# A change to a kernel

A Trainium2 kernel in raw Bass. Each change is traced through the code before it is run; then its result is given, and at the end why.

## The inputs

From the reference program:

~~~python
kernel_name = 'mk_prb_d1_jaxref_r4_a5c8c1'
~~~

The reference program's inputs, by name, type and shape:

~~~text
L0_attn_x: float32 [8, 1024, 256]
L0_attn_Wq: float32 [256, 1024]
L0_attn_bq: float32 [1024]
L0_attn_Wkv: float32 [256, 256]
L0_attn_bkv: float32 [256]
L0_attn_Wo: float32 [1024, 256]
L0_ffn_W_r: float32 [256, 256]
L0_ffn_W_k: float32 [256, 256]
L0_ffn_W_v: float32 [256, 256]
L0_ffn_mu_r: float32 [256]
L0_ffn_mu_k: float32 [256]
~~~

## The kernel

This version passes the check below. Parts that the changes do not touch are left out, as marked.

~~~python
import concourse.bass as bass
from concourse import mybir
from contextlib import ExitStack
B, T, E = 8, 1024, 256
H, D = 8, 128
P = 128
CT = E // P
CHUNK = 256
TPC = CHUNK // P
# ... lines 10 to 45 stand in the diff
    G_BANK[u] = (k + 1) % 3
G_ORDER = [(0, u) for it in range(LEAD, STEPS) for u in FILL[it]]
for lead in range(LEAD):
    G_ORDER += [(0, u) for u in FILL[STEPS + lead]] + [(1, u) for u in FILL[lead]]
G_FIRST = [(None, u) for u in START] + [(0, u) for lead in range(LEAD) for u in FILL[lead]]
def used_before(order, k):
    bank = G_BANK.get(order[k][1], 0)
    for back in range(1, len(order)):
        if G_BANK.get(order[k - back][1], 0) == bank:
            return k - back, order[k - back]
    return None
def t_banks(s):
    n = s // H + 1
# ... lines 59 to 64 stand in the diff
    x_v = x_d.rearrange("b (c t p) e -> (b c) p t e", t=TPC, p=P)
    out_v = out_d.rearrange("b (n p) e -> (b n) p e", p=P)
    with ExitStack() as ctx:
        def sb(name, shape, dt=F):
            return ctx.enter_context(nc.sbuf_tensor(name, shape, dt))
        def pb(name, shape):
            return ctx.enter_context(nc.psum_tensor(name, shape, F))
        def sem(name):
            return ctx.enter_context(nc.semaphore(name))
        wq = [sb(f"wq{i}", [P, CT, H * D], R) for i in range(2)]
        wkv = [sb(f"wkv{i}", [P, CT, 2 * D], R) for i in range(2)]
        wo = [sb(f"wo{i}", [P, H, E], R) for i in range(2)]
        wr = [sb(f"wr{i}", [P, CT, E], R) for i in range(2)]
        wk = [sb(f"wk{i}", [P, CT, E], R) for i in range(2)]
        wv = [sb(f"wv{i}", [P, CT, E], R) for i in range(2)]
        bq = sb("bq", [P, H])
        mu = sb("mu", [P, 4])
        omu = sb("omu", [P, 4])
        bkv = sb("bkv", [P, 2 * D])
# ... lines 84 to 94 stand in the diff
        vare = sb("vare", [P, TPC])
# ... lines 96 to 102 stand in the diff
        ka = sb("ka", [P, CT, CHUNK])
        kh = [sb(f"kh{i}", [P, CT, CHUNK], R) for i in range(2)]
        gate = sb("gate", [P, TPC, E])
        X = sb("X", [P, XBUF, T])
        bias = sb("bias", [P, XBUF])
        total = sb("total", [P, XBUF])
        rec = sb("rec", [P, XBUF])
        pt = [sb(f"pt{i}", [P, 2, NT, 2 * P], R) for i in range(2)]
        ot = [sb(f"ot{i}", [P, H, P], R) for i in range(2)]
        pS = [pb(f"pS{i}", [P, 2, 512]) for i in range(2)]
        pT = [pb(f"pT{i}", [P, 512]) for i in range(2)]
        pO = pb("pO", [P, 512])
        pG = pb("pG", [P, 512])
        x_loaded = [sem(f"x_loaded{c}") for c in range(NC)]
        mu_loaded = sem("mu_loaded")
        k_terms_loaded = sem("k_terms_loaded")
        q_terms_loaded = sem("q_terms_loaded")
        omu_ready = sem("omu_ready")
        NAMES = ("wkv", "wq0", "wq1", "wk", "wr", "wv", "wo0", "wo1")
        w_loaded = {name: sem(f"{name}_loaded") for name in NAMES}
# ... lines 123 to 128 stand in the diff
        var_ready = sem("var_ready")
        rstd_ready = sem("rstd_ready")
        xn_ready = sem("xn_ready")
        xnt_ready = sem("xnt_ready")
        xnt_zero = sem("xnt_zero")
        xt_ready = sem("xt_ready")
        kv_ready = sem("kv_ready")
        kt_hi = sem("kt_hi")
        kt_ready = sem("kt_ready")
        v_hi = sem("v_hi")
        v_ready = sem("v_ready")
        q_sum = sem("q_sum")
        q_hi = sem("q_hi")
        q_ready = sem("q_ready")
# ... lines 143 to 156 left out
        masked = sem("masked")
        exp_done = sem("exp_done")
        rec_ready = sem("rec_ready")
        normed = sem("normed")
        t_filled = sem("t_filled")
        t_hi = sem("t_hi")
        t_lo = sem("t_lo")
        pv_done = sem("pv_done")
        o_hi = sem("o_hi")
        o_lo = sem("o_lo")
        dve_passed = sem("dve_passed")
        pool_passed = sem("pool_passed")
        STAGE = {"wq0": X[:, 0:CT, 0:H * D // 2],
                 "wq1": X[:, 0:CT, H * D // 2:H * D],
                 "wkv": X[:, 2, 0:CT * 2 * D].rearrange("p (t n) -> p t n", t=CT),
                 "wk": X[:, 3, 0:CT * E].rearrange("p (t n) -> p t n", t=CT),
                 "wr": X[:, 2:2 + CT, T - E:T],
                 "wv": gate[:, :, :],
                 "wo0": X[:, 0:H // 2, E:2 * E],
                 "wo1": X[:, 0:H // 2, 2 * E:3 * E]}
        W = {"wq0": [w[:, :, 0:H * D // 2] for w in wq], "wq1": [w[:, :, H * D // 2:H * D] for w in wq],
             "wkv": wkv, "wk": wk, "wr": wr, "wv": wv,
             "wo0": [w[:, 0:H // 2, :] for w in wo], "wo1": [w[:, H // 2:H, :] for w in wo]}
        LATE = {1: ("wr", slice(0, CT)), 2: ("wv", slice(0, CT)),
                3: ("wo0", slice(0, 2)), 4: ("wo0", slice(2, 4)), 5: ("wo1", slice(0, 2)), 6: ("wo1", slice(2, 4))}
        def chunk_no(b, c):
            return 0 if b is None else b * NC + c
        def g_bank(*u):
            k = G_BANK.get(u, 0)
            return pS[k - 1][:, 1, :] if k else pG[:, :]
        block = ctx.enter_context(nc.Block())
        @block.sync
        def _(sp):
            sp.dma_start(xtok[:, 0, :, :], x_v[0, :, :, :]).then_inc(x_loaded[0], 16)
            def load(name, src):
                sp.dma_start(STAGE[name], src.rearrange("(t p) n -> p t n", p=P)).then_inc(w_loaded[name], 16)
            load("wkv", wkv_d)
            load("wq0", wq_d[:, 0:H * D // 2])
            sp.dma_start(kpos[:, :, :], petok_d.rearrange("(n p) d -> p n d", p=P)).then_inc(k_terms_loaded, 16)
            load("wk", wk_d)
            load("wq1", wq_d[:, H * D // 2:H * D])
# ... lines 198 to 204 left out
            for i, name in enumerate(("wo0", "wo1")):
                sp.dma_start(STAGE[name], wo_v[:, i * H // 2:(i + 1) * H // 2, :]).then_inc(w_loaded[name], 16)
            def store(b, c, t):
                sp.wait_ge(out_ready, b * NT + c * TPC + t + 1)
                sp.dma_start(out_v[bass.ds(b * NT + c * TPC + t, 1), :, :].rearrange("a p e -> (a p) e"),
                             xtok[:, c, t, :]).then_inc(stored[c], 16)
            with sp.Fori(0, B) as b:
                for c in range(NC):
                    for t in range(TPC):
                        store(b, c, t)
                    sp.wait_ge(stored[c], (b + 1) * (16 * TPC))
# ... lines 216 to 218 left out
            for c in range(NC):
                sp.wait_ge(stored[c], 16 * TPC * B)
                sp.wait_ge(x_loaded[c], 16 * (B + 1))
        @block.gpsimd
        def _(pool):
            nc.gpsimd.memset(ident[:, :], 0.0).then_inc(consts, 1)
            nc.gpsimd.memset(half[:, :], -0.5).then_inc(consts, 1)
            nc.gpsimd.memset(mask[:, :], 0.0).then_inc(consts, 1)
# ... lines 227 to 235 stand in the diff
            def split_xt(n, slot):
                pool.wait_ge(xnt_ready, n + 1)
                nc.gpsimd.tensor_tensor(xt[1][:, slot, :, :], xnt[:, slot, :, 1:CHUNK + 1],
                                        xt[0][:, slot, :, :].bitcast(F), ALU.subtract).then_inc(xt_ready, 1)
# ... lines 240 to 263 stand in the diff
                    if kind == "Q":
# ... lines 265 to 281 stand in the diff
                        split_xt(chunk_no(b, c), c % 2)
                    elif kind == "KV" and c < NC:
                        split_v(chunk_no(b, c), c)
                    elif kind == "Q":
                        split_q(chunk_no(b, c), c % 2, p, 0)
            inv_std(0)
            split_xt(0, 0)
            pool.wait_ge(k_terms_loaded, 32)
            nc.gpsimd.tensor_tensor(kpos[:, :, :], kpos[:, :, :],
                                    bkv[:, 0:D].rearrange("p (a n) -> p a n", a=1).broadcast_to((P, NT, D)),
# ... lines 292 to 298 stand in the diff
                turn(0, it)
            with pool.Fori(0, B) as b:
                for it in range(LEAD, STEPS):
                    turn(b, it)
                for it in range(LEAD):
                    turn(b, STEPS + it)
                    turn(b + 1, it)
        @block.scalar
        def _(act):
# ... lines 308 to 311 left out
            def weight_hi(name, tiles):
                act.wait_ge(w_loaded[name], 16)
                nc.scalar.copy(W[name][0][:, tiles, :], STAGE[name][:, tiles, :]).then_inc(w_hi[name], 1)
            def xt_out(b, c):
                n = chunk_no(b, c)
                slot = c % 2
                act.wait_ge(filled["XT"], n + 1)
                g = g_bank("XT", c, 0).rearrange("p (t n) -> p t n", t=CT)
                if c % NC:
                    nc.scalar.copy(xnt[:, slot, :, 0:1], xnt[:, 1 - slot, :, CHUNK:CHUNK + 1])
                nc.scalar.copy(xt[0][:, slot, :, :], g)
                nc.scalar.copy(xnt[:, slot, :, 1:CHUNK + 1], g).then_inc(xnt_ready, 1)
            def kt_out(b, c):
                act.wait_ge(filled["KT"], chunk_no(b, c) + 1)
                k0 = (c % NC) * CHUNK
                nc.scalar.activation(kt[0][:, k0:k0 + CHUNK], g_bank("KT", c, 0)[:, 0:CHUNK], ACT.Copy, scale=-1.0
                                     ).then_inc(kt_hi, 1)
# ... lines 329 to 338 stand in the diff
                for t in range(CT):
                    m = (1 - which) * CT + t
                    nc.scalar.activation(mix[:, t, :], xnt[:, slot, t, 0:CHUNK], ACT.Copy,
                                         scale=omu[:, m:m + 1]).then_inc(prev_ready, 1)
            def mix_out(n, which):
# ... lines 344 to 358 stand in the diff
                    for m, (k, nk) in enumerate(t_banks(s)):
                        u = T_FIRST[s] + m
                        act.wait_ge(t_filled, b * T_BODY + u + 1)
# ... lines 362 to 374 stand in the diff
                    elif kind == "KT":
                        if c == NC:
                            act.wait_ge(s_filled, (b + 1) * STEPS)
                        kt_out(b, c)
                    elif kind == "KV" and c < NC:
                        v_out(b, c)
                    elif kind == "FK":
                        act.wait_ge(filled["FK"], b * NC + c + 1)
# ... lines 383 to 386 left out
                    elif kind == "FR":
                        act.wait_ge(filled["FR"], b * NC + c + 1)
                        nc.scalar.activation(gate[:, :, :], g_bank(kind, c, p).rearrange("p (t n) -> p t n", t=TPC),
                                             ACT.Tanh, scale=0.5).then_inc(tanh_ready, 1)
                    elif kind == "Q":
                        q_out(b, c, p)
                c, i = it // PER, it % PER
                if it < STEPS:
                    if i == 0:
                        mix_before(chunk_no(b, c), c % 2, 1)
                    if i == MIX_AT - 1:
                        act.wait_ge(xnt_ready, chunk_no(b, c + 1) + 1)
                        if c == NC - 1:
                            act.wait_ge(xnt_zero, b + 2)
# ... lines 401 to 413 stand in the diff
            xt_out(None, 0)
            act.wait_ge(xnt_ready, 1)
            act.wait_ge(xnt_zero, 1)
            act.wait_ge(omu_ready, 1)
            mix_before(0, 0, 0)
            weight_hi("wq0", slice(0, CT))
            weight_hi("wq1", slice(0, CT))
            kt_out(None, 0)
# ... lines 422 to 428 stand in the diff
                if it in LATE:
                    weight_hi(*LATE[it])
            with act.Fori(0, B) as b:
                for it in range(LEAD, STEPS):
                    turn(b, it)
                for it in range(LEAD):
# ... lines 435 to 437 left out
        def _(dve):
            def norm_stats(n, slot, b):
                dve.wait_ge(x_loaded[slot], 16 if b is None else 16 * ((b + 1) if slot else (b + 2)))
                for t in range(TPC):
                    nc.vector.bn_stats(stats[:, t, :], xtok[:, slot, t, :]).then_inc(bn_done, 1)
                dve.wait_ge(bn_done, n * 2 * TPC + TPC)
                dve.sem_inc(dve_passed, 1)
                for t in range(TPC):
                    nc.vector.bn_aggr(mv[:, t, :], stats[:, t, :]).then_inc(bn_done, 1)
                dve.wait_ge(bn_done, n * 2 * TPC + 2 * TPC)
                nc.vector.tensor_scalar_add(vare[:, :], mv[:, :, 1], EPS).then_inc(var_ready, 1)
            def norm_apply(n, slot):
                dve.wait_ge(rstd_ready, n + 1)
                for t in range(TPC):
                    nc.vector.tensor_scalar(xn[:, t, :], xtok[:, slot, t, :], mv[:, t, 0:1], rstd[:, t:t + 1],
                                            ALU.subtract, ALU.mult).then_inc(xn_ready, 1)
            def kv_out(b, c):
                n = chunk_no(b, c)
# ... lines 456 to 464 stand in the diff
                dve.wait_ge(kt_hi, chunk_no(b, c) + 1)
                k0 = (c % NC) * CHUNK
                nc.vector.scalar_tensor_tensor(kt[1][:, k0:k0 + CHUNK], g_bank("KT", c, 0)[:, 0:CHUNK], -1.0,
                                               kt[0][:, k0:k0 + CHUNK].bitcast(F), ALU.mult, ALU.subtract
                                               ).then_inc(kt_ready, 1)
            def q_out(b, c, p):
                n = chunk_no(b, c)
                dve.wait_ge(filled["Q"], chunk_no(b, c) * PAIRS + p + 1)
                if b is not None or p > 1:
                    dve.wait_ge(q_ready, 2 * (n * PAIRS + p - 1))
                t0 = (c % NC) * CHUNK
                for i in range(2):
                    h = 2 * p + i
                    nc.vector.scalar_tensor_tensor(qtmp[:, p % 2, i, :],
                                                   g_bank("Q", c, p)[:, i * CHUNK:(i + 1) * CHUNK], bq[:, h:h + 1],
                                                   pet[:, t0:t0 + CHUNK], ALU.add, ALU.add).then_inc(q_sum, 1)
            def token_mix(n, slot, which):
                n = 2 * n + which
                x_now = xnt[:, slot, :, 1:CHUNK + 1]
                dve.wait_ge(prev_ready, n * CT + CT)
                for t in range(CT):
                    m = (1 - which) * CT + t
                    nc.vector.scalar_tensor_tensor(mix[:, t, :], x_now[:, t, :], mu[:, m:m + 1], mix[:, t, :],
                                                   ALU.mult, ALU.add).then_inc(mix_ready, 1)
# ... lines 489 to 491 left out
            def weight_lo(name, tiles, done=1):
                dve.wait_ge(w_hi[name], done)
                nc.vector.tensor_tensor(W[name][1][:, tiles, :], STAGE[name][:, tiles, :],
                                        W[name][0][:, tiles, :].bitcast(F), ALU.subtract).then_inc(w_lo[name], 1)
            weight_lo("wkv", slice(0, CT))
            dve.wait_ge(mu_loaded, 16)
            nc.vector.tensor_scalar(omu[:, :], mu[:, :], -1.0, 1.0, ALU.mult, ALU.add).then_inc(omu_ready, 1)
            weight_lo("wq0", slice(0, CT))
            weight_lo("wq1", slice(0, CT))
            dve.wait_ge(kpos_ready, 1)
            kv_out(None, 0)
            token_mix(0, 0, 0)
            kt_out(None, 0)
            dve.wait_ge(q_terms_loaded, 32)
            q_out(None, 0, 0)
# ... lines 507 to 523 stand in the diff
                    for m, (k, nk) in enumerate(t_banks(s)):
                        u = T_FIRST[s] + m
                        dve.wait_ge(t_hi, b * T_BODY + u + 1)
                        nc.vector.tensor_tensor(pt[1][:, (s // 2) % 2, k:k + nk, half_q],
# ... lines 528 to 533 stand in the diff
                        if c == NC:
                            nc.vector.memset(xnt[:, 0, :, 0:1], 0.0).then_inc(xnt_zero, 1)
                    elif kind == "KV":
                        kv_out(b, c)
                    elif kind == "KT":
                        kt_out(b, c)
                    elif kind == "Q":
                        q_out(b, c, p)
                    elif kind == "FV":
                        dve.wait_ge(tanh_ready, n + 1)
                        dve.wait_ge(filled["FV"], n + 1)
                        nc.vector.scalar_tensor_tensor(gate[:, :, :], gate[:, :, :], 1.0,
                                                       g_bank(kind, c, p).rearrange("p (t n) -> p t n", t=TPC),
                                                       ALU.add, ALU.mult).then_inc(gated_ready, 1)
                        dve.wait_ge(gated_ready, n + 1)
                        nc.vector.scalar_tensor_tensor(xtok[:, c, :, :], gate[:, :, :], 0.5, xtok[:, c, :, :],
                                                       ALU.mult, ALU.add).then_inc(mixed, 1)
                    elif kind == "WO":
                        dve.wait_ge(mixed, n + 1)
                        dve.wait_ge(filled["WO"], b * NT + c * TPC + p + 1)
                        nc.vector.tensor_tensor(xtok[:, c, p, :], g_bank(kind, c, p)[:, 0:E], xtok[:, c, p, :], ALU.add
                                                ).then_inc(out_ready, 1)
# ... lines 556 to 568 stand in the diff
                        token_mix(n, (c + 1) % 2, 0)
# ... lines 570 to 576 stand in the diff
                        m = mask[:, T - w:T]
                        o = X[:, j, 0:w]
                    else:
                        scores = pS[s % 2][:, :, 0:w // 2]
                        m = mask[:, T - w:T].rearrange("p (a n) -> p a n", a=2)
                        o = X[:, j, 0:w].rearrange("p (a n) -> p a n", a=2)
                    if s >= XBUF:
                        dve.wait_ge(t_filled, b * T_BODY + T_FIRST[s - XBUF + 1])
                    elif not first_row:
                        dve.wait_ge(t_filled, (b - 1) * T_BODY + T_FIRST[STEPS + s - XBUF + 1])
                    dve.wait_ge(s_filled, b * STEPS + s + 1)
                    dve.sem_inc(dve_passed, 1)
# ... lines 589 to 599 stand in the diff
                    name, tiles = LATE[it]
                    weight_lo(name, tiles, len([x for i, x in LATE.items() if i <= it and x[0] == name]))
            with dve.Fori(0, B) as b:
                for it in range(LEAD, STEPS):
                    turn(b, it)
                for it in range(LEAD):
# ... lines 606 to 608 left out
        def _(pe):
            PASSES = ((0, 0), (0, 1), (1, 0))
            def product(out, terms, start=True):
                n = len(terms) * len(PASSES)
                k = 0
                for a, m in terms:
                    for i, j in PASSES:
                        last = nc.tensor.matmul(out, a[i], m[j], start=start and k == 0, stop=k == n - 1)
                        k += 1
                return last
            def wait_emptied(b, u):
                kind, c, p = u
                n = chunk_no(b, c)
                if kind == "XT":
                    pe.wait_ge(xnt_ready, n + 1)
                elif kind == "KV":
                    pe.wait_ge(kv_ready, 2 * n + 2)
                elif kind == "KT":
                    pe.wait_ge(kt_ready, n + 1)
                elif kind == "Q":
                    pe.wait_ge(q_sum, (n * PAIRS + p) * 2 + 2)
                elif kind == "FK":
                    pe.wait_ge(relu_ready, n + 1)
                elif kind == "FR":
                    pe.wait_ge(tanh_ready, n + 1)
                elif kind == "FV":
                    pe.wait_ge(gated_ready, n + 1)
                else:
                    pe.wait_ge(out_ready, b * NT + c * TPC + p + 1)
            def fill(b, u, row, place):
                kind, c, p = u
                out = g_bank(kind, c, p)
                if row is None:
# ... lines 642 to 650 left out
                slot = c % 2
                if kind == "XT":
                    pe.wait_ge(xn_ready, n * TPC + TPC)
                    for ct in range(CT):
                        for t in range(TPC):
                            o = ct * CHUNK + t * P
                            last = nc.tensor.transpose(out[:, o:o + P], xn[:, t, ct * P:(ct + 1) * P], ident[:, :])
                elif kind == "KV":
                    pe.wait_ge(xt_ready, n + 1)
                    for t in range(TPC):
                        last = product(out[:, t * 2 * D:(t + 1) * 2 * D],
                                       [([x[:, slot, ct, t * P:(t + 1) * P] for x in xt],
                                         [w[:, ct, :] for w in wkv]) for ct in range(CT)])
# ... lines 664 to 670 stand in the diff
                        last = product(out[:, i * CHUNK:(i + 1) * CHUNK],
                                       [([w[:, ct, h * D:(h + 1) * D] for w in wq],
                                         [x[:, slot, ct, :] for x in xt]) for ct in range(CT)])
                elif kind == "FK":
                    pe.wait_ge(mix_split, (b * NC + c) * 2 + 1)
                    for j in range(CT):
                        last = product(out[:, j * CHUNK:(j + 1) * CHUNK],
                                       [([w[:, ct, j * P:(j + 1) * P] for w in wk],
                                         [m[:, ct, :] for m in mh]) for ct in range(CT)])
                elif kind == "FR":
                    pe.wait_ge(mix_split, (b * NC + c) * 2 + 2)
                    for t in range(TPC):
                        last = product(out[:, t * E:(t + 1) * E],
                                       [([m[:, ct, t * P:(t + 1) * P] for m in mh],
                                         [w[:, ct, :] for w in wr]) for ct in range(CT)])
                elif kind == "FV":
                    pe.wait_ge(ka_split, b * NC + c + 1)
                    for t in range(TPC):
                        last = product(out[:, t * E:(t + 1) * E],
                                       [([m[:, ct, t * P:(t + 1) * P] for m in kh],
                                         [w[:, ct, :] for w in wv]) for ct in range(CT)])
                elif kind == "WO":
                    pe.wait_ge(o_lo, (b * NT + c * TPC + p + 1) * PAIRS)
                    last = product(out[:, 0:E], [([o[:, h, :] for o in ot], [w[:, h, :] for w in wo])
                                                for h in range(H)])
                last.then_inc(filled[kind], 1)
            def turn(b, it, row=None, place=0):
                first_row = isinstance(b, int)
                first = it - PV_LAG
                if 0 <= first < STEPS and first % 2 == 0:
                    pair = first // 2
                    nk = first // H + 1
                    if first % PER == 0:
                        pe.wait_ge(v_ready, b * NC + first // PER + 1)
                    if pair or not first_row:
                        pe.wait_ge(o_lo, b * (STEPS // 2) + pair)
                    pe.wait_ge(t_lo, b * T_BODY + T_FIRST[first + 2])
                    last = product(pO[:, 0:2 * P],
                                   [([x[:, k, :] for x in v], [x[:, pair % 2, k, :] for x in pt])
                                    for k in range(nk)])
# ... lines 711 to 717 stand in the diff
                            pe.wait_ge(t_lo, b * T_BODY + u - 1)
                        for i in range(nk):
                            last = nc.tensor.transpose(pT[u % 2][:, i * P:(i + 1) * P],
                                                       X[:, s % XBUF, (k + i) * P:(k + i + 1) * P],
                                                       ident[:, :])
                        last.then_inc(t_filled, 1)
                for u in FILL[it]:
# ... lines 725 to 738 stand in the diff
                        wait_emptied(b, [u for it in range(SHARED) for u in FILL[it]
                                         if G_BANK[u] == s - SHARED + 1][-1])
                    halves = 1 if qi < 4 else 2
# ... lines 742 to 751 stand in the diff
                if u[0] == "Q" and u[2] % 2 == 0:
                    pe.wait_ge(w_lo[f"wq{u[2] // 2}"], 1)
                fill(None, u, None, 0)
            pe.wait_ge(w_lo["wk"], 1)
            for it in range(LEAD):
                if ("FR", 0, 0) in FILL[it]:
# ... lines 758 to 762 left out
            with pe.Fori(0, B) as b:
                for it in range(LEAD, STEPS):
                    turn(b, it, b, 0)
                for it in range(LEAD):
                    turn(b, STEPS + it, b, 0)
                    turn(b + 1, it, b, 1)
def _positions():
    import numpy as np
    pos = np.arange(T, dtype=np.float32)[:, None]
    inv = np.exp(np.float32(-np.log(10000.0)) * np.arange(0, D, 2, dtype=np.float32) / np.float32(D))
    ang = (pos * inv.astype(np.float32)[None, :]).astype(np.float32)
    pe = np.zeros((T, D), np.float32)
# ... lines 775 to 777 left out
def kernel(L0_attn_x, L0_attn_Wq, L0_attn_bq, L0_attn_Wkv, L0_attn_bkv, L0_attn_Wo, L0_ffn_W_r, L0_ffn_W_k,
           L0_ffn_W_v, L0_ffn_mu_r, L0_ffn_mu_k):
    import numpy as np
    import concourse.bacc as bacc
    from concourse.bass_utils import run_bass_kernel_spmd
    pe = _positions()
    arrays = {
# ... lines 785 to 788 left out
        "wr": np.asarray(L0_ffn_W_r).T,
        "wk": np.asarray(L0_ffn_W_k).T,
        "wv": np.asarray(L0_ffn_W_v).T,
        "bq": np.asarray(L0_attn_bq).reshape(H, D).T,
        "bkv": np.tile(np.asarray(L0_attn_bkv)[None, :], (P, 1)),
        "mu": np.concatenate([np.asarray(L0_ffn_mu_r).reshape(CT, P), np.asarray(L0_ffn_mu_k).reshape(CT, P)]).T,
        "pet": pe.T,
# ... lines 796 to 802 stand in the diff
    build(nc, *args, out)
    r = run_bass_kernel_spmd(nc, [{name + "_dram": a for name, a in arrays.items()}], core_ids=[0])
    return r.results[0]["out_dram"]
~~~

## The check

Each version is built for the chip and then run in the instruction-level simulator with its race detector on. The run must end, and the outputs must be finite and agree with the reference within bounds. A version can fail by a data race, a semaphore race, a deadlock, NaN or inf, wrong values, a read of memory that it has not written, or a refusal by the build. The simulator fills memory that was never written with NaN and refuses most reads of bytes that still belong to an earlier tile.

## Change 1, to the kernel above

~~~diff
--- before.py
+++ after.py
@@ -10,36 +10,36 @@
 NC = T // CHUNK
 NT = T // P
 PAIRS = H // 2
+SUB = P // H
 STEPS = NT * H
 SCALE = float(D) ** -0.5
 EPS = 1e-5
 MASKED = 1e30
 HUGE = 3e38
-T_LAG = 3
-PV_LAG = 6
-XBUF = 4
+T_LAG = 5
+PV_LAG = 8
+XBUF = 6
 MIX_AT = 12
-LEAD = 7
+LEAD = 8
 LAST_IT = STEPS + LEAD
 PER = TPC * H
 def fillers():
     at = {it: [] for it in range(LAST_IT)}
     for c in range(NC):
-        turns = {2: ("FK", c, 0), 4: ("Q", c, 3), 7: ("XT", c + 1, 0), 8: ("FV", c, 0),
-                 9: ("KV", c + 1, 0), 10: ("Q", c + 1, 0), 11: ("KT", c + 1, 0), 12: ("Q", c + 1, 1),
-                 13: ("WO", c, 0), 14: ("Q", c + 1, 2)}
+        turns = {1: ("FK", c, 0), 4: ("FR", c, 0), 5: ("XT", c + 1, 0), 6: ("FV", c, 0),
+                 7: ("KV", c + 1, 0), 8: ("Q", c + 1, 0), 9: ("KT", c + 1, 0), 10: ("Q", c + 1, 1),
+                 11: ("Q", c + 1, 2), 13: ("Q", c + 1, 3), 15: ("WO", c, 0)}
         if c == NC - 1:
-            turns = {2: ("FK", c, 0), 4: ("Q", c, 3), 7: ("XT", c + 1, 0), 8: ("FV", c, 0),
-                     9: ("KV", c + 1, 0), 11: ("Q", c + 1, 0), 12: ("Q", c + 1, 1), 13: ("WO", c, 0),
-                     14: ("Q", c + 1, 2), 15: ("KT", c + 1, 0)}
+            turns = {i: u for i, u in turns.items() if u[0] not in ("KT", "WO")} | {14: ("WO", c, 0), 15: ("KT", c + 1, 0)}
         for i, u in sorted(turns.items()):
             at[c * PER + i].append(u)
-        at[c * PER + PER + 5].append(("WO", c, 1))
     for c in range(NC):
-        at[c * PER + 6].append(("FR", c, 0))
+        at[c * PER + PER + 7].append(("WO", c, 1))
     return at
 FILL = fillers()
-START = [("XT", 0, 0), ("KV", 0, 0), ("KT", 0, 0)] + [("Q", 0, p) for p in range(PAIRS - 1)]
+START = [("XT", 0, 0), ("KV", 0, 0), ("KT", 0, 0)] + [("Q", 0, p) for p in range(PAIRS)]
+def width(s):
+    return s // H * P + (s % H + 1) * SUB
 SHARED = NT // 2 * H
 G_BANK = {u: k % 3 for k, u in enumerate(START)}
 for k, u in enumerate([u for it in range(SHARED) for u in FILL[it]]):
@@ -59,6 +59,8 @@
     return [(k, min(4, n - k)) for k in range(0, n, 4)]
 T_FIRST = [sum(len(t_banks(r)) for r in range(s)) for s in range(STEPS + 1)]
 T_BODY = T_FIRST[STEPS]
+N_FIRST = [sum(1 if r % H == H - 1 else 2 for r in range(s)) for s in range(STEPS + 1)]
+N_BODY = N_FIRST[STEPS]
 def build(nc, x_d, wq_d, wkv_d, wo_d, wr_d, wk_d, wv_d, bq_d, bkv_d, mu_d, pet_d, petok_d, out_d):
     F, R = mybir.dt.float32, mybir.dt.float32r
     ALU, ACT = mybir.AluOpType, mybir.ActivationFunctionType
@@ -84,11 +86,13 @@
         kpos = sb("kpos", [P, NT, D])
         pet = sb("pet", [P, T])
         mask = sb("mask", [P, T])
+        steps_of = sb("steps_of", [P, H, SUB])
         ident = sb("ident", [P, P])
         kt = [sb(f"kt{i}", [P, T], R) for i in range(2)]
         v = [sb(f"v{i}", [P, NT, D], R) for i in range(2)]
         xtok = sb("xtok", [P, NC, TPC, E])
         xn = sb("xn", [P, TPC, E])
+        kv = sb("kv", [P, TPC, 2 * D])
         stats = sb("stats", [P, TPC, 6])
         mv = sb("mv", [P, TPC, 2])
         rstd = sb("rstd", [P, TPC])
@@ -96,7 +100,7 @@
         half = sb("half", [P, TPC])
         xnt = sb("xnt", [P, 2, CT, CHUNK + 1])
         xt = [sb(f"xt{i}", [P, 2, CT, CHUNK], R) for i in range(2)]
-        qt = [sb(f"qt{i}", [P, 2, H, CHUNK], R) for i in range(2)]
+        qt = [sb(f"qt{i}", [P, 2, CHUNK // SUB, H, SUB], R) for i in range(2)]
         qtmp = sb("qtmp", [P, 2, 2, CHUNK])
         mix = sb("mix", [P, CT, CHUNK])
         mh = [sb(f"mh{i}", [P, CT, CHUNK], R) for i in range(2)]
@@ -123,6 +127,8 @@
         w_hi = {name: sem(f"{name}_hi") for name in NAMES}
         w_lo = {name: sem(f"{name}_lo") for name in NAMES}
         consts = sem("consts")
+        tri_made = sem("tri_made")
+        tri_ready = sem("tri_ready")
         kpos_ready = sem("kpos_ready")
         filled = {k: sem(f"filled_{k}") for k in ("XT", "KV", "KT", "Q", "FK", "FR", "FV", "WO")}
         bn_done = sem("bn_done")
@@ -227,9 +233,19 @@
             pool.wait_ge(consts, 3)
             nc.gpsimd.affine_select(out=ident[:, :], in_=ident[:, :], compare_op=ALU.not_equal, fill=1.0,
                                     base=0, pattern=[[-1, P]], channel_multiplier=1).then_inc(consts, 1)
-            tri = mask[:, T - P:T]
-            nc.gpsimd.affine_select(out=tri, in_=tri, compare_op=ALU.is_ge, fill=MASKED,
-                                    base=0, pattern=[[-1, P]], channel_multiplier=1).then_inc(consts, 1)
+            nc.gpsimd.memset(steps_of[:, :, :], MASKED).then_inc(tri_made, 1)
+            pool.wait_ge(tri_made, 1)
+            nc.gpsimd.affine_select(out=steps_of[:, :, :], in_=steps_of[:, :, :], compare_op=ALU.is_ge, fill=0.0,
+                                    base=0, pattern=[[-SUB, H], [0, SUB]], channel_multiplier=1
+                                    ).then_inc(tri_made, 1)
+            pool.wait_ge(tri_made, 2)
+            nc.gpsimd.affine_select(out=steps_of[:, :, :], in_=steps_of[:, :, :], compare_op=ALU.is_ge, fill=0.0,
+                                    base=SUB - 1, pattern=[[SUB, H], [0, SUB]], channel_multiplier=-1
+                                    ).then_inc(tri_made, 1)
+            pool.wait_ge(tri_made, 3)
+            nc.gpsimd.affine_select(out=steps_of[:, :, :], in_=steps_of[:, :, :], compare_op=ALU.is_gt, fill=0.0,
+                                    base=0, pattern=[[SUB, H], [1, SUB]], channel_multiplier=-1
+                                    ).then_inc(tri_made, 1)
             def inv_std(n):
                 pool.wait_ge(var_ready, n + 1)
                 nc.gpsimd.tensor_tensor(rstd[:, :], vare[:, :], half[:, :], ALU.pow).then_inc(rstd_ready, 1)
@@ -240,24 +256,27 @@
             def split_v(n, c):
                 pool.wait_ge(v_hi, n + 1)
                 tiles = slice(c * TPC, (c + 1) * TPC)
-                nc.gpsimd.tensor_tensor(v[1][:, tiles, :], xn[:, :, D:2 * D], v[0][:, tiles, :].bitcast(F),
+                nc.gpsimd.tensor_tensor(v[1][:, tiles, :], kv[:, :, D:2 * D], v[0][:, tiles, :].bitcast(F),
                                         ALU.subtract).then_inc(v_ready, 1)
             def split_q(n, slot, p, i):
                 pool.wait_ge(q_hi, n * PAIRS + p + 1)
                 h = 2 * p + i
-                nc.gpsimd.tensor_tensor(qt[1][:, slot, h, :], qtmp[:, p % 2, i, :], qt[0][:, slot, h, :].bitcast(F),
-                                        ALU.subtract).then_inc(q_ready, 1)
+                nc.gpsimd.tensor_tensor(qt[1][:, slot, :, h, :],
+                                        qtmp[:, p % 2, i, :].rearrange("p (t q) -> p t q", q=SUB),
+                                        qt[0][:, slot, :, h, :].bitcast(F), ALU.subtract).then_inc(q_ready, 1)
             def split_mix(n, which):
                 pool.wait_ge(mix_hi, 2 * n + which + 1)
                 nc.gpsimd.tensor_tensor(mh[1][:, :, :], mix[:, :, :], mh[0][:, :, :].bitcast(F),
                                         ALU.subtract).then_inc(mix_split, 1)
             def turn(b, it):
-                s = it - 1
+                s = it - 2
                 if 0 <= s < STEPS:
-                    w = (s // H + 1) * P
+                    w = width(s)
                     j = s % XBUF
                     pool.wait_ge(rec_ready, b * STEPS + s + 1)
                     pool.sem_inc(pool_passed, 1)
+                    if s % H < H - 1:
+                        nc.gpsimd.memset(X[:, j, w:(s // H + 1) * P], 0.0).then_inc(normed, 1)
                     nc.gpsimd.tensor_scalar(X[:, j, 0:w], X[:, j, 0:w], rec[:, j:j + 1], 1.0,
                                             ALU.mult, ALU.mult).then_inc(normed, 1)
                 for kind, c, p in FILL[it - 1] if it else []:
@@ -265,17 +284,17 @@
                         split_q(chunk_no(b, c), c % 2, p, 1)
                 c, i = it // PER, it % PER
                 if it < STEPS:
-                    if i == 2:
+                    if i == 1:
                         inv_std(chunk_no(b, c + 1))
                     if i == 2:
                         split_mix(chunk_no(b, c), 1)
-                    if i == 4:
+                    if i == 3:
                         pool.wait_ge(ka_hi, b * NC + c + 1)
                         nc.gpsimd.tensor_tensor(kh[1][:, :, :], ka[:, :, :], kh[0][:, :, :].bitcast(F),
                                                 ALU.subtract).then_inc(ka_split, 1)
                     if i == MIX_AT + 1:
                         split_mix(chunk_no(b, c + 1), 0)
-                elif it == STEPS + 4:
+                elif it == STEPS + 6:
                     split_v(chunk_no(b, NC), 0)
                 for kind, c, p in FILL[it]:
                     if kind == "XT":
@@ -292,7 +311,7 @@
                                     ALU.add).then_inc(kpos_ready, 1)
             split_v(0, 0)
             split_mix(0, 0)
-            for p in range(PAIRS - 1):
+            for p in range(PAIRS):
                 split_q(0, 0, p, 0)
                 split_q(0, 0, p, 1)
             for it in range(LEAD):
@@ -329,10 +348,11 @@
             def v_out(b, c):
                 act.wait_ge(kv_ready, 2 * chunk_no(b, c) + 2)
                 tiles = slice((c % NC) * TPC, (c % NC + 1) * TPC)
-                nc.scalar.copy(v[0][:, tiles, :], xn[:, :, D:2 * D]).then_inc(v_hi, 1)
+                nc.scalar.copy(v[0][:, tiles, :], kv[:, :, D:2 * D]).then_inc(v_hi, 1)
             def q_out(b, c, p):
                 act.wait_ge(q_sum, (chunk_no(b, c) * PAIRS + p) * 2 + 2)
-                nc.scalar.copy(qt[0][:, c % 2, 2 * p:2 * p + 2, :], qtmp[:, p % 2, :, :]).then_inc(q_hi, 1)
+                nc.scalar.copy(qt[0][:, c % 2, :, 2 * p:2 * p + 2, :].rearrange("p t i q -> p i t q"),
+                               qtmp[:, p % 2, :, :].rearrange("p i (t q) -> p i t q", q=SUB)).then_inc(q_hi, 1)
             def mix_before(n, slot, which):
                 if which or not isinstance(n, int):
                     act.wait_ge(mix_split, 2 * n + which)
@@ -344,15 +364,22 @@
                 act.wait_ge(mix_ready, (2 * n + which + 1) * CT)
                 nc.scalar.copy(mh[0][:, :, :], mix[:, :, :]).then_inc(mix_hi, 1)
             def turn(b, it):
+                s = it - 1
+                if 0 <= s < STEPS:
+                    w = width(s)
+                    j = s % XBUF
+                    act.wait_ge(masked, b * STEPS + s + 1)
+                    nc.scalar.activation(X[:, j, 0:w], X[:, j, 0:w], ACT.Exp, bias=bias[:, j:j + 1],
+                                         scale=-1.0, accum_out=total[:, j:j + 1]).then_inc(exp_done, 1)
                 first = it - PV_LAG
                 if 0 <= first < STEPS and first % 2 == 0:
                     pair = first // 2
                     act.wait_ge(pv_done, b * (STEPS // 2) + pair + 1)
-                    h = first % H
-                    if h == 0 and not (isinstance(b, int) and pair == 0):
+                    q0 = first % H * SUB
+                    if q0 == 0 and not (isinstance(b, int) and pair == 0):
                         act.wait_ge(filled["WO"], b * NT + first // H)
-                    nc.scalar.copy(ot[0][:, h:h + 2, :],
-                                   pO[:, 0:2 * P].rearrange("p (h q) -> p h q", h=2)).then_inc(o_hi, 1)
+                    nc.scalar.copy(ot[0][:, :, q0:q0 + 2 * SUB].rearrange("p h (t q) -> p t h q", t=2),
+                                   pO[:, 0:2 * P].rearrange("p (t h q) -> p t h q", t=2, h=H)).then_inc(o_hi, 1)
                 s = it - T_LAG
                 if 0 <= s < STEPS:
                     half_q = slice((s % 2) * P, (s % 2 + 1) * P)
@@ -362,13 +389,6 @@
                         nc.scalar.copy(pt[0][:, (s // 2) % 2, k:k + nk, half_q],
                                        pT[u % 2][:, 0:nk * P].rearrange("p (k q) -> p k q", k=nk)
                                        ).then_inc(t_hi, 1)
-                s = it - 1
-                if 0 <= s < STEPS:
-                    w = (s // H + 1) * P
-                    j = s % XBUF
-                    act.wait_ge(masked, b * STEPS + s + 1)
-                    nc.scalar.activation(X[:, j, 0:w], X[:, j, 0:w], ACT.Exp, bias=bias[:, j:j + 1],
-                                         scale=-1.0, accum_out=total[:, j:j + 1]).then_inc(exp_done, 1)
                 for kind, c, p in FILL[it]:
                     if kind == "XT":
                         xt_out(b, c)
@@ -401,13 +421,13 @@
                         mix_before(chunk_no(b, c + 1), (c + 1) % 2, 0)
                     if i == 2:
                         mix_out(chunk_no(b, c), 1)
-                    if i == 4:
+                    if i == 3:
                         act.wait_ge(square_ready, b * NC + c + 1)
                         nc.scalar.copy(kh[0][:, :, :], ka[:, :, :]).then_inc(ka_hi, 1)
                     if i == MIX_AT + 1:
                         act.wait_ge(filled["FR"], b * NC + c + 1)
                         mix_out(chunk_no(b, c + 1), 0)
-                elif it == STEPS + 4:
+                elif it == STEPS + 6:
                     act.wait_ge(pv_done, (b + 1) * (STEPS // 2))
                     v_out(b, NC)
             weight_hi("wkv", slice(0, CT))
@@ -422,7 +442,7 @@
             v_out(None, 0)
             mix_out(0, 0)
             weight_hi("wk", slice(0, CT))
-            for p in range(PAIRS - 1):
+            for p in range(PAIRS):
                 q_out(None, 0, p)
             for it in range(LEAD):
                 turn(0, it)
@@ -456,9 +476,12 @@
                 dve.wait_ge(filled["KV"], chunk_no(b, c) + 1)
                 g = g_bank("KV", c, 0).rearrange("p (t n) -> p t n", t=TPC)
                 tiles = slice((c % NC) * TPC, (c % NC + 1) * TPC)
-                nc.vector.tensor_tensor(xn[:, :, 0:D], g[:, :, 0:D], kpos[:, tiles, :], ALU.add
+                if not (b is None):
+                    dve.wait_ge(v_ready, n)
+                    dve.wait_ge(filled["KT"], n)
+                nc.vector.tensor_tensor(kv[:, :, 0:D], g[:, :, 0:D], kpos[:, tiles, :], ALU.add
                                         ).then_inc(kv_ready, 1)
-                nc.vector.tensor_tensor(xn[:, :, D:2 * D], g[:, :, D:2 * D],
+                nc.vector.tensor_tensor(kv[:, :, D:2 * D], g[:, :, D:2 * D],
                                         bkv[:, D:2 * D].rearrange("p (a n) -> p a n", a=1).broadcast_to((P, TPC, D)),
                                         ALU.add).then_inc(kv_ready, 1)
             def kt_out(b, c):
@@ -507,17 +530,22 @@
             weight_lo("wk", slice(0, CT))
             q_out(None, 0, 1)
             q_out(None, 0, 2)
-            dve.wait_ge(consts, 5)
+            q_out(None, 0, 3)
+            dve.wait_ge(tri_made, 4)
+            dve.wait_ge(consts, 4)
+            nc.vector.tensor_reduce(mask[:, T - SUB:T], steps_of[:, :, :].rearrange("p h c -> p c h"),
+                                    mybir.AxisListType.X, ALU.max).then_inc(tri_ready, 1)
+            dve.wait_ge(tri_ready, 1)
             def turn(b, it):
                 first_row = isinstance(b, int)
                 first = it - PV_LAG
                 if 0 <= first < STEPS and first % 2 == 0:
                     pair = first // 2
                     dve.wait_ge(o_hi, b * (STEPS // 2) + pair + 1)
-                    h = first % H
-                    nc.vector.tensor_tensor(ot[1][:, h:h + 2, :],
-                                            pO[:, 0:2 * P].rearrange("p (h q) -> p h q", h=2),
-                                            ot[0][:, h:h + 2, :].bitcast(F), ALU.subtract).then_inc(o_lo, 1)
+                    q0 = first % H * SUB
+                    o_out = [o[:, :, q0:q0 + 2 * SUB].rearrange("p h (t q) -> p t h q", t=2) for o in ot]
+                    nc.vector.tensor_tensor(o_out[1], pO[:, 0:2 * P].rearrange("p (t h q) -> p t h q", t=2, h=H),
+                                            o_out[0].bitcast(F), ALU.subtract).then_inc(o_lo, 1)
                 s = it - T_LAG
                 if 0 <= s < STEPS:
                     half_q = slice((s % 2) * P, (s % 2 + 1) * P)
@@ -528,6 +556,11 @@
                                                 pT[u % 2][:, 0:nk * P].rearrange("p (k q) -> p k q", k=nk),
                                                 pt[0][:, (s // 2) % 2, k:k + nk, half_q].bitcast(F),
                                                 ALU.subtract).then_inc(t_lo, 1)
+                s = it - 1
+                if 0 <= s < STEPS:
+                    j = s % XBUF
+                    dve.wait_ge(exp_done, b * STEPS + s + 1)
+                    nc.vector.reciprocal(rec[:, j:j + 1], total[:, j:j + 1]).then_inc(rec_ready, 1)
                 for kind, c, p in FILL[it]:
                     n = chunk_no(b, c)
                     if kind == "XT":
@@ -556,13 +589,12 @@
                 c, i = it // PER, it % PER
                 if it < STEPS:
                     n = chunk_no(b, c)
-                    if i == 2:
+                    if i == 0:
                         norm_stats(chunk_no(b, c + 1), (c + 1) % NC, b)
                     elif i == 1:
                         token_mix(n, c % 2, 1)
-                    elif i == 5:
-                        dve.wait_ge(v_ready, n + 1)
-                        dve.wait_ge(filled["KT"], n + 1)
+                    elif i == 3:
+                        dve.wait_ge(filled["XT"], n + 1)
                         norm_apply(chunk_no(b, c + 1), (c + 1) % NC)
                     elif i == MIX_AT:
                         n = chunk_no(b, c + 1)
@@ -570,7 +602,7 @@
                 s = it
                 if s < STEPS:
                     qi = s // H
-                    w = (qi + 1) * P
+                    w = width(s)
                     j = s % XBUF
                     if qi < 4:
                         scores = pS[s % 2][:, 0, 0:w]
@@ -589,11 +621,6 @@
                     nc.vector.tensor_tensor_reduce(out=o, in0=scores, in1=m, scale=SCALE, scalar=HUGE,
                                                    op0=ALU.add, op1=ALU.min,
                                                    accum_out=bias[:, j:j + 1]).then_inc(masked, 1)
-                s = it - 1
-                if 0 <= s < STEPS:
-                    j = s % XBUF
-                    dve.wait_ge(exp_done, b * STEPS + s + 1)
-                    nc.vector.reciprocal(rec[:, j:j + 1], total[:, j:j + 1]).then_inc(rec_ready, 1)
             for it in range(LEAD):
                 turn(0, it)
                 if it in LATE:
@@ -664,7 +691,7 @@
                 elif kind == "KT":
                     pe.wait_ge(kv_ready, 2 * n + 2)
                     for t in range(TPC):
-                        last = nc.tensor.transpose(out[:, t * P:(t + 1) * P], xn[:, t, 0:D], ident[:, :])
+                        last = nc.tensor.transpose(out[:, t * P:(t + 1) * P], kv[:, t, 0:D], ident[:, :])
                 elif kind == "Q":
                     for i in range(2):
                         h = 2 * p + i
@@ -711,7 +738,7 @@
                     last.then_inc(pv_done, 1)
                 s = it - T_LAG
                 if 0 <= s < STEPS:
-                    pe.wait_ge(normed, b * STEPS + s + 1)
+                    pe.wait_ge(normed, b * N_BODY + N_FIRST[s + 1])
                     for m, (k, nk) in enumerate(t_banks(s)):
                         u = T_FIRST[s] + m
                         if u >= 2 or not first_row:
@@ -725,14 +752,13 @@
                     fill(b, u, row, place)
                 s = it
                 if s < STEPS:
-                    qi, h = s // H, s % H
-                    c, t = qi // TPC, qi % TPC
-                    w = (qi + 1) * P
+                    qi = s // H
+                    c = qi // TPC
+                    w = width(s)
                     n = chunk_no(b, c)
                     if s % PER == 0:
                         pe.wait_ge(kt_ready, n + 1)
-                    if t == 0:
-                        pe.wait_ge(q_ready, n * H + h + 1)
+                        pe.wait_ge(q_ready, n * H + H)
                     if s >= 2 or not first_row:
                         pe.wait_ge(masked, b * STEPS + s - 1)
                     if SHARED <= s < SHARED + 2:
@@ -742,10 +768,11 @@
                     wn = w // halves
                     for a in range(halves):
                         last = product(pS[s % 2][:, a, 0:wn],
-                                       [([q[:, c % 2, h, t * P:(t + 1) * P] for q in qt],
+                                       [([q[:, c % 2, s % PER, :, :].rearrange("p h q -> p (h q)")
+                                         for q in qt],
                                          [k[:, a * wn:(a + 1) * wn] for k in kt])])
                     last.then_inc(s_filled, 1)
-            pe.wait_ge(consts, 5)
+            pe.wait_ge(consts, 4)
             fill(None, START[0], None, 0)
             pe.wait_ge(w_lo["wkv"], 1)
             for u in START[1:]:
@@ -796,7 +823,7 @@
         "petok": pe,
     }
     arrays = {name: np.ascontiguousarray(a) for name, a in arrays.items()}
-    nc = bacc.Bacc("TRN2", target_bir_lowering=False, num_devices=1)
+    nc = bacc.Bacc("TRN2", target_bir_lowering=False, num_devices=1, dynamic_dma_scratch_size=1024)
     args = [nc.dram_tensor(name + "_dram", a.shape, mybir.dt.from_np(a.dtype), kind="ExternalInput").ap()
             for name, a in arrays.items()]
     out = nc.dram_tensor("out_dram", (B, T, E), mybir.dt.float32, kind="ExternalOutput").ap()
~~~

### Trace

1. The diff in order.
 - Constants: `T_LAG` 3→5, `PV_LAG` 6→8, `XBUF` 4→6, `LEAD` 7→8, new `SUB` = 16; `FILL` and `START` are rescheduled; `width(s)` is new.
 - `N_FIRST`/`N_BODY` count `normed`.
 - Buffers: `steps_of`, `kv`, and `qt` in a new layout; `X`, `bias`, `total`, `rec` grow with `XBUF`.
 - Semaphores `tri_made`, `tri_ready`.
 - Pool: mask built in four instructions, a memset of the tail of X, lag 2 in `turn`.
 - ACT: exp moved to the head of `turn`, new `ot` and `qt` patterns, `v_out` at STEPS+6.
 - DVE: `kv` waits, a mask reduce, reciprocal moved earlier, norm steps at i = 0 and 3, `width(s)`.
 - PE: `kv` for KT, `normed` counts, `q_ready` at chunk start, new `q` view, `consts` 4.
 - DMA scratch 1024.

2. Space. Large items in bytes: weights 16384+4096+16384+12288 = 49152; biases and mu 1088; kpos, pet, mask 12288; steps_of and ident 1024; kt and v 16384; xtok 8192; xn and kv 4096; statistics about 88; xnt 4112; xt 8192; qt 32768; qtmp 4096; mix, mh, ka, kh, gate 14336; X 24576; bias, total, rec 72; pt 32768; ot 8192. The sum is about 221424. The Trainium skill's SBUF page gives 224 KiB active, 229376 bytes; less 1024 of scratch that is 228352. It fits. PSUM stays at 4+2+1+1 = 8 banks.

3. Mask. After the band selects, `steps_of[p,h,c]` stays MASKED only for 16h ≤ p ≤ 16h+15 and 16h + c - p > 0, so the max over h masks c > q for p = 16h + q. The scores use `q[:, c % 2, s % PER, :, :]` as `(h q)`, the same partition order. Each pool instruction waits on its predecessor through `tri_made`; DVE waits `tri_made` 4 and `consts` 4 (mask memset included), then `tri_ready` 1. Sound.

4. Who fills the columns that the transposes read? For s=0, w = 16, exp and normalise cover 0:16 and `memset(X[:, j, w:128], 0.0)` covers the rest. Two increments for s%8 < 7, one for s%8 = 7; `N_FIRST[s+1]` counts exactly those: 2 at s=0, 15 at s=7. The PE wait is right.

5. `kv`. `kv_out` for chunk n waits `v_ready` n and `filled["KT"]` n, so split and transposes of chunk n-1 are over; ACT's read precedes the split through `v_hi`. For c = NC, KV fills at it 55, KT at 63, V is split at 70, and the next `kv_out` is in `turn(b+1, 7)`. `xn` is guarded by `filled["XT"]`, n+1. No overlap.

6. Does FV at it 6, now inside the lead, read `wv` before it is split? Any explicit wait would be in lines left out. PE's score s=5 precedes it and waits `masked` 4, which DVE reaches in turn 3, after `weight_lo("wv")` in turn 2. The order holds in DVE's queue, which the skill's TensorE page calls strict FIFO. The stage buffer `gate` is overwritten by tanh at it 4, but ACT has first waited `masked` 4 for exp s=3. Closed.

7. Output path. Pair `first` is taken at it = first+8; its second step was transposed at first+6, and `t_lo` `T_FIRST[first + 2]` covers it. `pt` slots: step 2p+4 is copied at it 2p+9, after ACT's `pv_done` wait at 2p+8. WO of block qi comes at 8qi+15 (62 for qi = 6), after the last pair at 8qi+14; ACT's wait on `filled["WO"]` guards the reuse of `ot`. No cycle appears.

8. X slots within a row. Step s uses slot s % 6, and DVE waits `t_filled` at `T_FIRST[s - XBUF + 1]`, so s=6 waits for the transposes of s=0. Step 0 is transposed by PE at it 5, before it 6. For the middle step s=40 the wait covers step 34, same slot 4. Right inside the row.

9. X slots across rows. Does `T_FIRST[STEPS + s - XBUF + 1]` name the last user of the slot? The index restarts with each row, and 64 % 6 = 4. Slot 0 was last used by step 60, slot 1 by 61, slot 2 by 62, slot 3 by 63. For s=0 of row 1 the wait is `T_FIRST[59]`, covering steps up to 58; s=1 reaches only 59, s=2 only 60, s=3 only 61. With four slots 64 % 4 = 0, and s=0 waited for step 60 exactly. The wait is two steps short.

10. Does another order close it? The loop runs `turn(b, 64)`, `turn(b+1, 0)`, `turn(b, 65)`. PE transposes step 60 at it = 60+5 = 65, behind score 0 of row 1. DVE's write `X[:, 0, 0:16]` waits `s_filled` for that score, `masked` order on its own queue, and `t_filled` through step 58. DVE's turn 64 only adds `t_hi` of step 59. Nothing waits for step 60's transposes.

11. The opposite order? PE's turn 65 waits `normed` through step 60 and `t_lo` up to a count of u-1 in the old row; neither depends on the `masked` of new step 0. So after score 0 the DVE write and PE's read of `X[:, 0, 0:128]` for k=0 are both free to run, on bytes 0:16 of one slot. PE may thus transpose raw scores of the next row in place of step 60's probabilities. Steps 61 to 63 repeat this in slots 1 to 3.

12. Weighing. Space, mask, `kv`, the lead schedule and the output path hold on the printed lines. The row boundary does not: at the first passage from row 0 to row 1, X slot 0 is written by VectorE and read by TensorE with no semaphore between them. Wrong values could follow, but the unordered pair exists on every schedule, and a detector meets it first. Forecast: a data race in SBUF.

Verdict before the run: it fails with a data race (chance of passing: 3 in 100).

### Result

The version failed with a data race.

~~~text
RaceCondition: Single-core race (core 0)
WRITE(X) without proper synchronization with prior op READ(X) which is PE instruction #1550, but this WRITE is only synchronized with PE instructions through #1549.
Prior Instruction I-6236 :  PE Matmult wait:S[t_lo]>=R[PE_tmp_6233] out=[dt.float32@pT0_set:[[512, 128], [1, 128]]] in=[dt.float32@ident_set:[[128, 128], [1, 128]], dt.float32@X_set:[[6144, 128], [1, 128]]] start_tensor_calc=True stop_tensor_calc=True is_transpose=True tile_size=(128, 128) tile_position=(0, 0) 
Current Instruction I-3503 : DVE TENSOR_TENSOR_REDUCE_ADD_MIN out=[dt.float32@X_set:[[6144, 128], [1, 16]], dt.float32@bias_set:[[6, 128], [1, 1]]] in=[dt.float32@pS0_set:[[1024, 128], [1, 16]], dt.float32@mask_set+1008:[[1024, 128], [1, 16]], 300000000000000000000000000000000000000, 0.08838834764831845] isa_opcode=174 verify=True op_name=TENSOR_TENSOR_REDUCE_ADD_MIN rd1_en=True subdim=0 shape=CustomDveShape.TTSS imm2=0.0 row=1 perf_max=0 stateful=False 
~~~

## Trying a fix

Step 9 found it: X slot 0, written over its first 16 columns by I-3503 as step 0, is still read by PE #1550 (I-6236), step 60's first transpose. The ordering through #1549 ends likely at score 0. The wait must name each slot's last user.

~~~diff
--- before.py
+++ after.py
@@ -616,5 +616,5 @@
                         dve.wait_ge(t_filled, b * T_BODY + T_FIRST[s - XBUF + 1])
                     elif not first_row:
-                        dve.wait_ge(t_filled, (b - 1) * T_BODY + T_FIRST[STEPS + s - XBUF + 1])
+                        dve.wait_ge(t_filled, (b - 1) * T_BODY + T_FIRST[s + (STEPS - 1 - s) // XBUF * XBUF + 1])
                     dve.wait_ge(s_filled, b * STEPS + s + 1)
                     dve.sem_inc(dve_passed, 1)
~~~

The new index names steps 60, 61, 62, 63, 58, 59 for slots 0 to 5. The risk is deadlock: DVE step s now waits for PE's turn 65+s of the old row. Those transposes need `t_lo` only through step 59+s, which DVE's turn 64+s, earlier in its queue, supplies, and PE's score s needs `masked` only through step s-2. No space changes. Left-out waits at the row boundary could still hide a second fault. Chance of passing: 87 in 100.

The patched version failed with a data race.

~~~text
PsumBankConflict: PSUM bank conflict (core 0): PE WRITE(pG) and the earlier DVE READ(pG) both use PSUM bank 7, partitions 0-31, and nothing orders them: the earlier instruction is DVE instruction #491 and engine PE is only synchronized with DVE instructions through #485. Two engines may not access one 2048-byte PSUM bank within the same 32-partition quadrant at the same time, reads included and whether or not their bytes overlap (here partitions 0-127 on DVE and 0-127 on PE): the bank is one single-ported RAM per partition and the hardware does not arbitrate. On trn2 the NEFF runs to completion and NRT reports TRAINIUM_NC_ERROR_TYPE_PSUM_COLLISION (NRT_EXEC_COMPLETED_WITH_ERR, code 1004), a colliding read can return corrupted data and a colliding Activation or DVE write is mostly dropped; measured for every pairing of a PE write, an Activation read or write and a DVE read or write in one block, clean across quadrants and across banks. Order the two with a semaphore wait, or put them on different banks. (neuron-cc's scheduler fences such pairs, in a pass concourse does not run; Tile s
~~~

### A second try, on top of the first

The first fault is gone; one it hid shows. The message, cut at its end, sets a PE write of pG against DVE read #491, with PE ordered through #485. Change 1 puts `WO` (3, 1) at turn 71, last user of pG in `G_ORDER`, before `Q` (1, 0) at turn 8. At that fill PE knows `t_lo` of step 1. DVE then runs a reciprocal, two FV operations, the score of step 6 and `WO`: six later, as 491 is after 485, if the score, which also writes out its accumulator, counts as two. So the left-out wait in `fill` likely misses a predecessor that wraps around with place 0. Before the change, wrapped predecessors had place 1. The `Q` fill must wait for all the previous row's `out_ready`; a wait beside the call keeps the new schedule.

~~~diff
--- before.py
+++ after.py
@@ -750,4 +750,6 @@
                         last.then_inc(t_filled, 1)
                 for u in FILL[it]:
+                    if it == LEAD:
+                        pe.wait_ge(out_ready, b * NT)
                     fill(b, u, row, place)
                 s = it
~~~

At turn 8 PE now waits until DVE has read `WO` (3, 1) of the previous row, so pG is free for `Q` (1, 0). In row 0 the wait is for zero. PE filled that `WO` in turn 71, before turn 8, and DVE needs nothing from turn 8 to reach it, so no cycle arises. The other two banks wrap around to users of place 1, as before. A further fault in later rows remains possible. Chance of passing: 84 in 100.

The patched version passed the check.

The passing run had both waits in place and was not run on a chip. It confirms that they suffice together; that the left-out wait in `fill` misses the wrapped predecessor stays a guess. The patch cures: `b * NT` counts exactly through `WO` (3, 1). That the pair is `WO` (3, 1) and `Q` (1, 0) is inferred from the count of six and the schedule, since the printed message names neither; the passing run agrees with it. If the guess about `fill` holds, the general place to mend is that left-out wait. The first try's sentence that DVE step s waits for PE's turn 65+s holds only for steps 0 to 3; steps 4 and 5 wait for turns 63 and 64.

## Why change 1 failed

A wait that guards a reused slot must reach at least to the slot's last user. `T_FIRST[STEPS + s - XBUF + 1]` does so for every slot only where `XBUF` divides `STEPS`, since `s % XBUF` restarts in each row. The passing kernel had `XBUF = 4`, which divides 64, so its wait named the right step.

The second fault follows the same rule on a PSUM bank: a write by TensorE must be ordered after the bank's last reader, also where the order of fills wraps into the next row. The PSUM page of the Trainium skill says to guard by bank and quadrant, because two engines there at once collide. With `LEAD = 7`, the last user of `pG` in the wrapped order was `FR` of the next row, not a `WO` of the old one.

A chip is exposed too: the overview page calls unsynchronised concurrent access a real hazard (not run).

The trace in hindsight. The forecast was right for the first message. Steps 9 to 11 decided it, with the right slots.

Step 10 has one false statement: "DVE's turn 64 only adds `t_hi` of step 59". That turn also waits `o_hi`, since first = 64 - 8 = 56 is even, and `exp_done` for step 63. None of these orders step 60's transposes, so the finding stands. Step 11 says "bytes 0:16"; these are columns 0:16, which are 64 bytes of fp32.

Step 12 is wrong that "the lead schedule and the output path hold". The second run shows an unordered pair on `pG`: by the count above, `WO` (3, 1) of turn 71 and the fill at turn 8 of the next row, the first turn after its lead. Steps 6 and 7 followed the weights, `gate`, `pt` and `ot`, but not the bank that `WO` (3, 1) leaves to `Q` (1, 0) of the next row.

How much the scratch argument reserves per partition was a guess, and a build that reached the simulator settles that the kernel fits. Step 6 worked around left-out lines with an order visible in the print. The patched version passed with the waits for steps 61 to 63 mended as well; their races were never shown alone.

To carry over. When a ring's depth changes in a kernel that restarts its slot index every row, check that the steps per row divide by the new depth, or recompute the last user of each slot for the wait at the row boundary. Do the same for every PSUM bank when the schedule that wraps into the next row changes.
